# A change to a kernel

A Trainium2 kernel in Tile for eight cores. Each change is traced through the code before it is run; then its result is given, and at the end why.

## The inputs

From the reference program:

~~~python
kernel_name = 'mk_macaron_d1_jaxref_r8_393d83'
_drawn_inputs = setup_float32
def setup_float32(seed: int=0):
    np.random.seed(seed)
    _w = jnp.asarray
    def _L0_attn_setup():
        import math
        import jax, jax.numpy as jnp
        import numpy as np
        BATCH, LENGTH, D_MODEL, D_STATE = (8, 256, 128, 64)
        DT_MIN, DT_MAX = (0.001, 0.1)
        key = jax.random.key(0)
        k1, k2, k3, k4 = jax.random.split(key, 4)
        x = jax.random.normal(k1, (BATCH, LENGTH, D_MODEL), dtype=jnp.float32)
        log_dt = jax.random.uniform(k2, (D_MODEL,), dtype=jnp.float32) * (math.log(DT_MAX) - math.log(DT_MIN)) + math.log(DT_MIN)
        scale = 1.0 / math.sqrt(D_STATE)
        B = jax.random.normal(k3, (D_MODEL, D_STATE), dtype=jnp.float32) * scale
        C = jax.random.normal(k4, (D_MODEL, D_STATE), dtype=jnp.float32) * scale
        D = jnp.ones((D_MODEL,), dtype=jnp.float32)
        return {'x': x, 'log_dt': log_dt, 'B': B, 'C': C, 'D': D}
    _L0_attn_in = _L0_attn_setup()
    def _L0_ffn_setup():
        import jax, jax.numpy as jnp
        import numpy as np
        N_EMBD = 128
        N_EXPERTS = 8
        TOP_K = 2
        B, T = (4, 256)
        key = jax.random.key(0)
        ks = jax.random.split(key, 8)
        C, E, H = (N_EMBD, N_EXPERTS, 4 * N_EMBD)
        s_in = 1.0 / np.sqrt(C)
        s_hid = 1.0 / np.sqrt(H)
        x = jax.random.normal(ks[0], (B, T, C), dtype=jnp.float32)
        W1 = jax.random.uniform(ks[1], (E, C, H), minval=-s_in, maxval=s_in, dtype=jnp.float32)
        b1 = jax.random.uniform(ks[2], (E, H), minval=-s_in, maxval=s_in, dtype=jnp.float32)
        W2 = jax.random.uniform(ks[3], (E, H, C), minval=-s_hid, maxval=s_hid, dtype=jnp.float32)
        b2 = jax.random.uniform(ks[4], (E, C), minval=-s_hid, maxval=s_hid, dtype=jnp.float32)
        Wg = jax.random.uniform(ks[5], (C, E), minval=-s_in, maxval=s_in, dtype=jnp.float32)
        bg = jax.random.uniform(ks[6], (E,), minval=-s_in, maxval=s_in, dtype=jnp.float32)
        return {'x': x, 'W1': W1, 'b1': b1, 'W2': W2, 'b2': b2, 'Wg': Wg, 'bg': bg}
    _L0_ffn_in = _L0_ffn_setup()
    _d = {'L0_attn_x': _L0_attn_in['x'], 'L0_attn_log_dt': _L0_attn_in['log_dt'], 'L0_attn_B': _L0_attn_in['B'], 'L0_attn_C': _L0_attn_in['C'], 'L0_attn_D': _L0_attn_in['D'], 'L0_ffn_W1': _L0_ffn_in['W1'], 'L0_ffn_b1': _L0_ffn_in['b1'], 'L0_ffn_W2': _L0_ffn_in['W2'], 'L0_ffn_b2': _L0_ffn_in['b2'], 'L0_ffn_Wg': _L0_ffn_in['Wg'], 'L0_ffn_bg': _L0_ffn_in['bg']}
    _x0 = _d['L0_attn_x']
    _d['L0_attn_x'] = jax.random.normal(jax.random.fold_in(jax.random.key(0), 1), (16, 256, 128), dtype=_x0.dtype)
    del _x0
    return _d
def setup_float32(seed=0):
    import zlib
    import numpy as np
    out = dict(_drawn_inputs(seed))
    spreads = {'L0_attn_D': (1.0, 0.2)}
    factors = {'L0_attn_log_dt': 64.0,
     'L0_attn_B': 64.0,
     'L0_attn_C': 64.0,
     'L0_ffn_b1': 5.063,
     'L0_ffn_b2': 4.234}
    for name, (base, spread) in spreads.items():
        noise = np.random.default_rng([zlib.crc32(name.encode()), seed]).standard_normal(out[name].shape)
        drawn = base * np.exp(spread * noise) if base else spread * noise
        out[name] = jnp.asarray(drawn.astype(out[name].dtype))
    for name, factor in factors.items():
        out[name] = (out[name] * factor).astype(out[name].dtype)
    return out
def setup_inputs():
    return {k: jnp.asarray(v).astype(jnp.bfloat16) for k, v in setup_float32(0).items()}
~~~

## The kernel

This version passes the check below.

~~~python
import numpy as np
import ml_dtypes
from concourse import mybir
from concourse.masks import make_identity
BF = mybir.dt.bfloat16
F32 = mybir.dt.float32
ACT = mybir.ActivationFunctionType
OP = mybir.AluOpType
CORES = ("core_a", "core_b", "hbm")
E, H, C, L = 8, 512, 128, 256
SHIFT = 0.25
EPS = 1e-5
def input_shard_spec():
    return {
        "L0_attn_x": (CORES, None, None),
        "L0_attn_log_dt": (CORES,),
        "L0_attn_B": (CORES, None),
        "L0_attn_C": (CORES, None),
        "L0_attn_D": (CORES,),
    }
def _tables():
    p = np.arange(128)
    m = np.arange(128)
    fw = np.zeros((128, 2, 4, 128))
    iv = np.zeros((128, 4, 2, 128))
    for i in range(2):
        t = 2 * p + i
        for q in range(4):
            f = (q % 2) * 128 + m
            ang = np.pi * ((np.outer(t, 2 * f + 1)) % 1024) / 512.0
            val = np.cos(ang) if q < 2 else -np.sin(ang)
            fw[:, i, q, :] = val
            iv[:, q, i, :] = val.T / 256.0
    return fw.astype(ml_dtypes.bfloat16), iv.astype(ml_dtypes.bfloat16)
def _ap(h):
    return h[tuple(slice(None) for _ in h.shape)]
def kernel(tc, ins, outs):
    nc = tc.nc
    x_d = _ap(ins["L0_attn_x"])
    out_d = _ap(outs[0])
    fw_np, iv_np = _tables()
    fw_d = nc.inline_tensor(fw_np, name="dft_fw")
    iv_d = nc.inline_tensor(iv_np, name="dft_iv")
    with (
        tc.sbuf_pool(name="const", bufs=1) as cp,
        tc.sbuf_pool(name="work", bufs=2) as wp,
        tc.sbuf_pool(name="hbuf", bufs=3) as hp,
        tc.psum_pool(name="ph", bufs=2) as php,
        tc.psum_pool(name="py", bufs=2) as pyp,
        tc.psum_pool(name="pm", bufs=2) as pmp,
    ):
        x_sb = cp.tile([128, 2, 2, 128], BF, name="x_sb")
        ldt = cp.tile([8, 2], BF, name="ldt")
        b_sb = cp.tile([8, 2, 64], BF, name="b_sb")
        c_sb = cp.tile([8, 2, 64], BF, name="c_sb")
        d_sb = cp.tile([1, 16], BF, name="d_sb")
        wg_sb = cp.tile([128, 8], BF, name="wg_sb")
        bg_sb = cp.tile([1, 8], BF, name="bg_sb")
        b1_sb = cp.tile([1, E, H], BF, name="b1_sb")
        b2_sb = cp.tile([8, 128], BF, name="b2_sb")
        GR = [(0, 1), (1, 2), (2, 4), (4, 8)]
        w1r = [cp.tile([128, hi - lo, H], BF, name=f"w1r{lo}") for lo, hi in GR]
        w2s = [cp.tile([128, hi - lo, 4, 128], BF, name=f"w2s{lo}") for lo, hi in GR]
        fw = cp.tile([128, 2, 4, 128], BF, name="fw")
        iv = cp.tile([128, 4, 2, 128], BF, name="iv")
        grp = {e: (g, e - lo) for g, (lo, hi) in enumerate(GR) for e in range(lo, hi)}
        w1_d = _ap(ins["L0_ffn_W1"])
        w2_d = _ap(ins["L0_ffn_W2"])
        def load_w1(eng, g):
            lo, hi = GR[g]
            eng.dma_start(out=w1r[g][:], in_=w1_d[lo:hi].rearrange("e c h -> c e h"))
        def load_w2(eng, g):
            lo, hi = GR[g]
            eng.dma_start(out=w2s[g][:], in_=w2_d[lo:hi].rearrange("e (p k) c -> p e k c", k=4))
        nc.sync.dma_start(out=x_sb[:], in_=x_d.rearrange("b (p i) c -> p b i c", i=2))
        nc.scalar.dma_start(out=b1_sb[:], in_=_ap(ins["L0_ffn_b1"])[None, :, :])
        nc.gpsimd.dma_start(out=wg_sb[:], in_=_ap(ins["L0_ffn_Wg"]))
        nc.gpsimd.dma_start(out=bg_sb[:], in_=_ap(ins["L0_ffn_bg"])[None, :])
        nc.gpsimd.dma_start(out=ldt[:], in_=_ap(ins["L0_attn_log_dt"]).rearrange("(h d) -> d h", h=2))
        nc.gpsimd.dma_start(out=b_sb[:], in_=_ap(ins["L0_attn_B"]).rearrange("(h d) n -> d h n", h=2))
        nc.gpsimd.dma_start(out=c_sb[:], in_=_ap(ins["L0_attn_C"]).rearrange("(h d) n -> d h n", h=2))
        nc.gpsimd.dma_start(out=d_sb[:], in_=_ap(ins["L0_attn_D"])[None, :])
        nc.gpsimd.dma_start(out=b2_sb[:], in_=_ap(ins["L0_ffn_b2"]))
        load_w1(nc.sync, 0)
        load_w2(nc.scalar, 0)
        load_w1(nc.sync, 1)
        load_w2(nc.scalar, 1)
        load_w1(nc.sync, 2)
        load_w2(nc.sync, 2)
        nc.sync.dma_start(out=fw[:], in_=_ap(fw_d))
        load_w1(nc.sync, 3)
        load_w2(nc.sync, 3)
        nc.sync.dma_start(out=iv[:], in_=_ap(iv_d))
        idf = cp.tile([128, 128], F32, name="idf")
        make_identity(nc, idf[:])
        idf = idf[:]
        idb = cp.tile([128, 128], BF, name="idb")
        nc.vector.tensor_copy(idb[:], idf)
        cen = cp.tile([128, 128], BF, name="cen")
        nc.vector.tensor_scalar(cen[:], idf, -1.0 / 128, None, op0=OP.add)
        posr = cp.tile([1, 128], BF, name="posr")
        nc.vector.memset(posr[:], 1.0 / (128 * SHIFT))
        negs = cp.tile([128, 128], BF, name="negs")
        nc.vector.memset(negs[:], -SHIFT)
        oner = cp.tile([1, 128], BF, name="oner")
        nc.vector.memset(oner[:], 1.0)
        nhalf = cp.tile([128, 4], F32, name="nhalf")
        nc.vector.memset(nhalf[:], -0.5)
        iota8 = cp.tile([128, 8], F32, name="iota8")
        nc.gpsimd.iota(iota8[:], pattern=[[1, 8]], base=0, channel_multiplier=0, allow_small_or_imprecise_dtypes=True)
        np1 = cp.tile([8, 2, 64], F32, name="np1")
        nc.gpsimd.iota(np1[:], pattern=[[0, 2], [1, 64]], base=1, channel_multiplier=0, allow_small_or_imprecise_dtypes=True)
        kk = cp.tile([128, 2, 128], F32, name="kk")
        nc.gpsimd.iota(kk[:], pattern=[[1, 2], [2, 128]], base=0, channel_multiplier=0, allow_small_or_imprecise_dtypes=True)
        kk_sb = kk[:].rearrange("a i p -> a (i p)")
        pg = pmp.tile([128, 8], F32, tag="m", name="pg")
        nc.tensor.matmul(pg[:], negs[:], wg_sb[:], start=True, stop=False)
        nc.tensor.matmul(pg[:], oner[:], bg_sb[:], start=False, stop=True)
        bgb = cp.tile([128, 8], F32, name="bgb")
        nc.vector.tensor_copy(bgb[:], pg[:])
        w1p = [cp.tile([128, 4, 128], BF, name=f"w1p{e}") for e in range(E)]
        def prep_w1(e):
            g, o = grp[e]
            pr = pmp.tile([128, H], F32, tag="m", name="pr")
            nc.tensor.matmul(pr[:], cen[:], w1r[g][:, o, :], start=True, stop=False)
            nc.tensor.matmul(pr[:], posr[:], b1_sb[:, e, :], start=False, stop=True)
            src = pr[:].rearrange("c (p k) -> c k p", k=4)
            if e % 2 == 0:
                nc.vector.tensor_copy(w1p[e][:], src)
            else:
                nc.scalar.copy(w1p[e][:], src)
        kh = cp.tile([128, 4, 16], BF, name="kh")
        khall = cp.tile([128, 8, 4, 16], BF, name="khall")
        ka = cp.tile([128, 4, 8, 16], BF, name="ka")
        kb = cp.tile([128, 4, 8, 16], BF, name="kb")
        def ssm_kernel():
            dt = wp.tile([8, 2], F32, name="dt")
            nc.scalar.activation(dt[:], ldt[:], ACT.Exp)
            nc.vector.tensor_scalar(dt[:], dt[:], -0.5, None, op0=OP.mult)
            z = wp.tile([8, 2, 64], F32, name="z")
            nc.vector.tensor_tensor(z[:], np1[:], dt[:].unsqueeze(2).to_broadcast([8, 2, 64]), op=OP.mult)
            ia = wp.tile([8, 128], F32, name="ia")
            nc.vector.reciprocal(ia[:], np1[:].rearrange("d h n -> d (h n)"))
            ez = wp.tile([8, 128], F32, name="ez")
            th = wp.tile([8, 128], F32, name="th")
            zf = z[:].rearrange("d h n -> d (h n)")
            nc.scalar.activation(ez[:], zf, ACT.Exp)
            nc.scalar.activation(th[:], zf, ACT.Tanh, scale=0.5)
            cb = wp.tile([8, 128], F32, name="cb")
            nc.vector.scalar_tensor_tensor(cb[:], ez[:], 1.0, th[:], op0=OP.add, op1=OP.mult)
            nc.vector.scalar_tensor_tensor(cb[:], cb[:], -2.0, ia[:], op0=OP.mult, op1=OP.mult)
            nc.vector.tensor_tensor(cb[:], cb[:], b_sb[:].rearrange("d h n -> d (h n)"), op=OP.mult)
            nc.vector.tensor_tensor(cb[:], cb[:], c_sb[:].rearrange("d h n -> d (h n)"), op=OP.mult)
            lz = wp.tile([8, 128], F32, name="lz")
            nc.vector.tensor_scalar(lz[:], zf, float(np.log(1e-10)), None, op0=OP.max)
            pt = pmp.tile([128, 16], F32, tag="m", name="pt")
            nc.tensor.transpose(pt[:, 0:8], lz[:], idf[0:8, 0:8])
            nc.tensor.transpose(pt[:, 8:16], cb[:], idf[0:8, 0:8])
            lt = wp.tile([128, 8], F32, name="lt")
            nc.vector.tensor_copy(lt[:], pt[:, 0:8])
            cbt = wp.tile([128, 8, 2], BF, name="cbt")
            nc.vector.memset(cbt[:], 0.0)
            nc.vector.tensor_copy(cbt[0:64, :, 0], pt[0:64, 8:16])
            nc.vector.tensor_copy(cbt[64:128, :, 1], pt[64:128, 8:16])
            pw = cp.tile([128, 8, 256], BF, name="pw")
            for g in range(2):
                ar = wp.tile([128, 4, 256], F32, tag="ar", name="ar")
                nc.gpsimd.tensor_tensor(ar[:], kk_sb.unsqueeze(1).to_broadcast([128, 4, 256]),
                                        lt[:, 4 * g:4 * g + 4].unsqueeze(2).to_broadcast([128, 4, 256]), op=OP.mult)
                nc.scalar.activation(pw[:, 4 * g:4 * g + 4, :], ar[:], ACT.Exp)
            pk = pmp.tile([128, 2, 2, 8], F32, tag="m", name="pk")
            for i in range(2):
                for d in range(8):
                    nc.tensor.matmul(pk[:, i, :, d], pw[:, d, 128 * i:128 * i + 128], cbt[:, d, :], start=True, stop=True)
            ks = wp.tile([128, 2, 16], BF, name="ks")
            nc.vector.tensor_copy(ks[:], pk[:].rearrange("p i h d -> p i (h d)"))
            nc.vector.tensor_tensor(ks[0:1, 0, :], pk[0:1, 0].rearrange("p h d -> p (h d)"), d_sb[:], op=OP.add)
            pf = pmp.tile([128, 4, 16], F32, tag="m", name="pf")
            for q in range(4):
                for i in range(2):
                    nc.tensor.matmul(pf[:, q, :], fw[:, i, q, :], ks[:, i, :], start=(i == 0), stop=(i == 1))
            nc.vector.tensor_copy(kh[:], pf[:])
            with tc.collective(replica_groups=[list(range(8))], shared_outs=[khall[:]], sems=1) as cc:
                (recv,) = cc.sems
                cc.remote_dma_broadcast_einops(khall[:].rearrange("p r q d -> p r (q d)"), kh[:].rearrange("p q d -> p (q d)"),
                                               remote_sem=recv, repeat="R p f -> S p R f")
                cc.wait_inc(recv, 16, acquire=[khall[:]])
            v = khall[:].rearrange("p r q d -> p q r d")
            nc.gpsimd.tensor_copy(ka[:, 0:2], v[:, 0:2])
            nc.gpsimd.tensor_copy(ka[:, 2:4], v[:, 0:2])
            nc.gpsimd.tensor_copy(kb[:, 0:2], v[:, 2:4])
            nc.gpsimd.tensor_scalar(kb[:, 2:4], v[:, 2:4], -1.0, None, op0=OP.mult)
        def layer_norm(src, tagp):
            st = wp.tile([128, 2, 6], F32, tag="st", name="st")
            mv = wp.tile([128, 2, 2], F32, tag="mv", name="mv")
            for i in range(2):
                nc.vector.bn_stats(st[:, i, :], src[:, i, :])
                nc.vector.bn_aggr(mv[:, i, :], st[:, i, :])
            ve = wp.tile([128, 2], F32, tag="ve", name="ve")
            nc.gpsimd.tensor_scalar(ve[:], mv[:, :, 1], EPS, None, op0=OP.add)
            rs = wp.tile([128, 2], F32, tag="rs", name="rs")
            nc.gpsimd.tensor_tensor(rs[:], ve[:], nhalf[:, 0:2], op=OP.pow)
            xn = wp.tile([128, 2, 128], BF, tag="xn", name="xn")
            for i in range(2):
                nc.vector.tensor_scalar(xn[:, i, :], src[:, i, :], mv[:, i, 0:1], rs[:, i:i + 1], op0=OP.subtract, op1=OP.mult)
            return xn
        def ln_gate(src):
            xn = layer_norm(src, "f")
            pt = pmp.tile([128, 256], BF, tag="m", name="ptx")
            for i in range(2):
                nc.tensor.transpose(pt[:, 128 * i:128 * i + 128], xn[:, i, :], idb[:])
            xT = wp.tile([128, 256], BF, tag="xT", name="xT")
            nc.scalar.activation(xT[:], pt[:], ACT.Copy, bias=SHIFT)
            plg = pmp.tile([128, 2, 8], F32, tag="m", name="plg")
            for i in range(2):
                nc.tensor.matmul(plg[:, i, :], xT[:, 128 * i:128 * i + 128], wg_sb[:], start=True, stop=True)
            lg = wp.tile([128, 2, 8], F32, tag="lg", name="lg")
            nc.vector.tensor_tensor(lg[:], plg[:], bgb[:].unsqueeze(1).to_broadcast([128, 2, 8]), op=OP.add)
            m8 = wp.tile([128, 2, 8], F32, tag="m8", name="m8")
            ix = wp.tile([128, 2, 8], mybir.dt.uint32, tag="ix", name="ix")
            for i in range(2):
                nc.vector.max(m8[:, i, :], lg[:, i, :])
            for i in range(2):
                nc.vector.max_index(ix[:, i, :], m8[:, i, :], lg[:, i, :])
            df = wp.tile([128, 2, 8], F32, tag="df", name="df")
            nc.vector.tensor_tensor(df[:], m8[:], m8[:, :, 0:1].to_broadcast([128, 2, 8]), op=OP.subtract)
            ex = wp.tile([128, 2, 8], F32, tag="ex", name="ex")
            nc.scalar.activation(ex[:], df[:], ACT.Exp)
            sm = wp.tile([128, 2], F32, tag="sm", name="sm")
            nc.vector.reduce_sum(sm[:], ex[:], axis=mybir.AxisListType.X)
            rc = wp.tile([128, 2], F32, tag="rc", name="rc")
            nc.vector.reciprocal(rc[:], sm[:])
            dp = wp.tile([128, 2], F32, tag="dp", name="dp")
            nc.vector.scalar_tensor_tensor(dp[:], ex[:, :, 1], -1.0, rc[:], op0=OP.add, op1=OP.mult)
            tp = wp.tile([128, 2], F32, tag="tp", name="tp")
            nc.scalar.activation(tp[:], dp[:], ACT.Tanh, scale=-0.5)
            w12 = wp.tile([128, 2, 2], F32, tag="w12", name="w12")
            nc.vector.tensor_scalar(w12[:, :, 0], tp[:], 0.25, 0.25, op0=OP.mult, op1=OP.add)
            nc.vector.tensor_scalar(w12[:, :, 1], tp[:], -0.25, 0.25, op0=OP.mult, op1=OP.add)
            eq = wp.tile([128, 2, 2, 8], F32, tag="eq", name="eq")
            nc.vector.tensor_tensor(eq[:], iota8[:].unsqueeze(1).unsqueeze(1).to_broadcast([128, 2, 2, 8]),
                                    ix[:, :, 0:2].unsqueeze(3).to_broadcast([128, 2, 2, 8]), op=OP.is_equal)
            nc.vector.tensor_tensor(eq[:], eq[:], w12[:].unsqueeze(3).to_broadcast([128, 2, 2, 8]), op=OP.mult)
            ww = wp.tile([128, 2, 8], F32, tag="ww", name="ww")
            nc.vector.tensor_tensor(ww[:], eq[:, :, 0], eq[:, :, 1], op=OP.add)
            pwT = pmp.tile([8, 256], F32, tag="m", name="pwT")
            for i in range(2):
                nc.tensor.transpose(pwT[:, 128 * i:128 * i + 128], ww[:, i, :], idf)
            wT = wp.tile([8, 256], BF, tag="wT", name="wT")
            nc.scalar.copy(wT[:], pwT[:])
            pb = pmp.tile([128, 2, 128], F32, tag="m", name="pb")
            for i in range(2):
                nc.tensor.matmul(pb[:, i, :], wT[:, 128 * i:128 * i + 128], b2_sb[:], start=True, stop=True)
            acc = wp.tile([128, 2, 128], F32, tag="acc", name="acc")
            nc.vector.tensor_tensor(acc[:], pb[:], src, op=OP.add)
            return xT, ww, acc
        def experts(state, last):
            xT, ww, acc = state
            for e in range(E):
                ph = php.tile([128, 4, 256], F32, tag="h", name="ph")
                for k in range(4):
                    nc.tensor.matmul(ph[:, k, :], w1p[e][:, k, :], xT[:], start=True, stop=True)
                h = hp.tile([128, 4, 256], BF, tag="hb", name="h")
                nc.scalar.activation(h[:], ph[:], ACT.Relu)
                py = pyp.tile([128, 2, 128], F32, tag="y", name="py")
                g, o = grp[e]
                for i in range(2):
                    for k in range(4):
                        nc.tensor.matmul(py[:, i, :], h[:, k, 128 * i:128 * i + 128], w2s[g][:, o, k, :],
                                         start=(k == 0), stop=(k == 3))
                if e == E - 1 and last is not None:
                    nxt = last
                else:
                    nxt = wp.tile([128, 2, 128], F32, tag=f"acc{e % 2}", name="nxt")[:]
                for i in range(2):
                    nc.vector.scalar_tensor_tensor(nxt[:, i, :], py[:, i, :], ww[:, i, e:e + 1], acc[:, i, :], op0=OP.mult, op1=OP.add)
                acc = nxt
            return acc
        def conv(src):
            xn = layer_norm(src, "c")
            px = pmp.tile([128, 4, 128], F32, tag="m", name="px")
            for q in range(4):
                for i in range(2):
                    nc.tensor.matmul(px[:, q, :], fw[:, i, q, :], xn[:, i, :], start=(i == 0), stop=(i == 1))
            ya = wp.tile([128, 4, 128], BF, tag="ya", name="ya")
            yb = wp.tile([128, 4, 128], BF, tag="yb", name="yb")
            pxf = px[:]
            kaf = ka[:].rearrange("p q r d -> p q (r d)")
            kbf = kb[:].rearrange("p q r d -> p q (r d)")
            nc.vector.tensor_tensor(ya[:], pxf, kaf, op=OP.mult)
            nc.vector.tensor_tensor(yb[:, 2:4], pxf[:, 0:2], kbf[:, 0:2], op=OP.mult)
            nc.vector.tensor_tensor(yb[:, 0:2], pxf[:, 2:4], kbf[:, 2:4], op=OP.mult)
            yy = wp.tile([128, 4, 128], BF, tag="yy", name="yy")
            nc.vector.tensor_tensor(yy[:], ya[:], yb[:], op=OP.add)
            po = pmp.tile([128, 2, 128], F32, tag="m", name="po")
            for i in range(2):
                for q in range(4):
                    nc.tensor.matmul(po[:, i, :], iv[:, q, i, :], yy[:, q, :], start=(q == 0), stop=(q == 3))
            x2 = wp.tile([128, 2, 128], F32, tag="x2", name="x2")
            nc.vector.tensor_tensor(x2[:], po[:], src, op=OP.add)
            return x2[:]
        ob = [cp.tile([128, 2, 128], BF, name=f"ob{b}") for b in range(2)]
        oa = [cp.tile([128, 8, 256], BF, name=f"oa{b}") for b in range(2)]
        def send(b):
            with tc.collective(replica_groups=[list(range(8))], shared_outs=[oa[b][:]], sems=1) as cc:
                (recv,) = cc.sems
                cc.remote_dma_broadcast_einops(oa[b][:], ob[b][:].rearrange("p i c -> p (i c)"), remote_sem=recv, repeat="R p f -> S p R f")
                cc.wait_inc(recv, 16, acquire=[oa[b][:]])
            nc.sync.dma_start(out=out_d.rearrange("(r b) (p i) c -> b p r (i c)", b=2, i=2)[b], in_=oa[b][:])
        s0 = ln_gate(x_sb[:, 0])
        for e in range(E):
            prep_w1(e)
        ssm_kernel()
        s1 = ln_gate(x_sb[:, 1])
        x1 = experts(s0, None)
        t0 = ln_gate(conv(x1))
        x1 = experts(s1, None)
        t1 = ln_gate(conv(x1))
        experts(t0, ob[0][:])
        send(0)
        experts(t1, ob[1][:])
        send(1)
~~~

## The check

Each version is built for the chip and then run in the instruction-level simulator with its race detector on. The run must end, and the outputs must be finite and agree with the reference within bounds. A version can fail by a data race, a semaphore race, a deadlock, NaN or inf, wrong values, a read of memory that it has not written, or a refusal by the build. The simulator fills memory that was never written with NaN and refuses most reads of bytes that still belong to an earlier tile. Tile gives a tile its slot at its first write; tiles of one tag take their slots in the order in which the code first writes them, while other ready work may be reordered; a deadlock over slots is found when the kernel is built.

## Change 1, to the kernel above

~~~diff
--- before.py
+++ after.py
@@ -74,26 +74,25 @@
             eng.dma_start(out=w2s[g][:], in_=w2_d[lo:hi].rearrange("e (p k) c -> p e k c", k=4))
         nc.sync.dma_start(out=x_sb[:], in_=x_d.rearrange("b (p i) c -> p b i c", i=2))
         nc.scalar.dma_start(out=b1_sb[:], in_=_ap(ins["L0_ffn_b1"])[None, :, :])
-        nc.gpsimd.dma_start(out=wg_sb[:], in_=_ap(ins["L0_ffn_Wg"]))
-        nc.gpsimd.dma_start(out=bg_sb[:], in_=_ap(ins["L0_ffn_bg"])[None, :])
-        nc.gpsimd.dma_start(out=ldt[:], in_=_ap(ins["L0_attn_log_dt"]).rearrange("(h d) -> d h", h=2))
-        nc.gpsimd.dma_start(out=b_sb[:], in_=_ap(ins["L0_attn_B"]).rearrange("(h d) n -> d h n", h=2))
-        nc.gpsimd.dma_start(out=c_sb[:], in_=_ap(ins["L0_attn_C"]).rearrange("(h d) n -> d h n", h=2))
-        nc.gpsimd.dma_start(out=d_sb[:], in_=_ap(ins["L0_attn_D"])[None, :])
-        nc.gpsimd.dma_start(out=b2_sb[:], in_=_ap(ins["L0_ffn_b2"]))
         load_w1(nc.sync, 0)
-        load_w2(nc.scalar, 0)
+        nc.scalar.dma_start(out=wg_sb[:], in_=_ap(ins["L0_ffn_Wg"]))
+        load_w2(nc.sync, 0)
+        nc.scalar.dma_start(out=ldt[:], in_=_ap(ins["L0_attn_log_dt"]).rearrange("(h d) -> d h", h=2))
         load_w1(nc.sync, 1)
-        load_w2(nc.scalar, 1)
+        nc.scalar.dma_start(out=b_sb[:], in_=_ap(ins["L0_attn_B"]).rearrange("(h d) n -> d h n", h=2))
+        nc.sync.dma_start(out=c_sb[:], in_=_ap(ins["L0_attn_C"]).rearrange("(h d) n -> d h n", h=2))
+        load_w2(nc.sync, 1)
         load_w1(nc.sync, 2)
         load_w2(nc.sync, 2)
         nc.sync.dma_start(out=fw[:], in_=_ap(fw_d))
         load_w1(nc.sync, 3)
         load_w2(nc.sync, 3)
         nc.sync.dma_start(out=iv[:], in_=_ap(iv_d))
-        idf = cp.tile([128, 128], F32, name="idf")
-        make_identity(nc, idf[:])
-        idf = idf[:]
+        idft = cp.tile([128, 128], F32, name="idft")
+        idf = idft[:]
+        nc.vector.memset(idf, 0.0)
+        nc.gpsimd.affine_select(out=idf, in_=idf, compare_op=OP.not_equal, fill=1.0, base=0,
+                                pattern=[[-1, 128]], channel_multiplier=1)
         idb = cp.tile([128, 128], BF, name="idb")
         nc.vector.tensor_copy(idb[:], idf)
         cen = cp.tile([128, 128], BF, name="cen")
@@ -108,17 +107,22 @@
         nc.vector.memset(nhalf[:], -0.5)
         iota8 = cp.tile([128, 8], F32, name="iota8")
         nc.gpsimd.iota(iota8[:], pattern=[[1, 8]], base=0, channel_multiplier=0, allow_small_or_imprecise_dtypes=True)
-        np1 = cp.tile([8, 2, 64], F32, name="np1")
-        nc.gpsimd.iota(np1[:], pattern=[[0, 2], [1, 64]], base=1, channel_multiplier=0, allow_small_or_imprecise_dtypes=True)
-        kk = cp.tile([128, 2, 128], F32, name="kk")
-        nc.gpsimd.iota(kk[:], pattern=[[1, 2], [2, 128]], base=0, channel_multiplier=0, allow_small_or_imprecise_dtypes=True)
-        kk_sb = kk[:].rearrange("a i p -> a (i p)")
-        pg = pmp.tile([128, 8], F32, tag="m", name="pg")
-        nc.tensor.matmul(pg[:], negs[:], wg_sb[:], start=True, stop=False)
-        nc.tensor.matmul(pg[:], oner[:], bg_sb[:], start=False, stop=True)
+        np1 = cp.tile([8, 64], F32, name="np1")
+        nc.gpsimd.iota(np1[:], pattern=[[1, 64]], base=1, channel_multiplier=0, allow_small_or_imprecise_dtypes=True)
+        kk = cp.tile([128, 128], F32, name="kk")
+        nc.gpsimd.iota(kk[:], pattern=[[2, 128]], base=0, channel_multiplier=0, allow_small_or_imprecise_dtypes=True)
+        ia = cp.tile([8, 64], F32, name="ia")
+        nc.vector.reciprocal(ia[:], np1[:])
+        nc.gpsimd.dma_start(out=bg_sb[:], in_=_ap(ins["L0_ffn_bg"])[None, :])
+        nc.gpsimd.dma_start(out=b2_sb[:], in_=_ap(ins["L0_ffn_b2"]))
+        nc.gpsimd.dma_start(out=d_sb[:], in_=_ap(ins["L0_attn_D"])[None, :])
         bgb = cp.tile([128, 8], F32, name="bgb")
-        nc.vector.tensor_copy(bgb[:], pg[:])
         w1p = [cp.tile([128, 4, 128], BF, name=f"w1p{e}") for e in range(E)]
+        def gate_bias():
+            pg = pmp.tile([128, 8], F32, tag="m", name="pg")
+            nc.tensor.matmul(pg[:], negs[:], wg_sb[:], start=True, stop=False)
+            nc.tensor.matmul(pg[:], oner[:], bg_sb[:], start=False, stop=True)
+            nc.vector.tensor_copy(bgb[:], pg[:])
         def prep_w1(e):
             g, o = grp[e]
             pr = pmp.tile([128, H], F32, tag="m", name="pr")
@@ -136,45 +140,59 @@
         def ssm_kernel():
             dt = wp.tile([8, 2], F32, name="dt")
             nc.scalar.activation(dt[:], ldt[:], ACT.Exp)
-            nc.vector.tensor_scalar(dt[:], dt[:], -0.5, None, op0=OP.mult)
+            yield
             z = wp.tile([8, 2, 64], F32, name="z")
-            nc.vector.tensor_tensor(z[:], np1[:], dt[:].unsqueeze(2).to_broadcast([8, 2, 64]), op=OP.mult)
-            ia = wp.tile([8, 128], F32, name="ia")
-            nc.vector.reciprocal(ia[:], np1[:].rearrange("d h n -> d (h n)"))
+            nc.vector.scalar_tensor_tensor(z[:], np1[:].unsqueeze(1).to_broadcast([8, 2, 64]), -0.5,
+                                           dt[:].unsqueeze(2).to_broadcast([8, 2, 64]), op0=OP.mult, op1=OP.mult)
+            zf = z[:].rearrange("d h n -> d (h n)")
+            lz = wp.tile([8, 128], F32, name="lz")
+            nc.vector.tensor_scalar(lz[:], zf, float(np.log(1e-10)), None, op0=OP.max)
+            ca = wp.tile([8, 2, 64], F32, name="ca")
+            nc.vector.tensor_tensor(ca[:], b_sb[:], c_sb[:], op=OP.mult)
+            nc.vector.scalar_tensor_tensor(ca[:], ca[:], -2.0, ia[:].unsqueeze(1).to_broadcast([8, 2, 64]), op0=OP.mult, op1=OP.mult)
             ez = wp.tile([8, 128], F32, name="ez")
             th = wp.tile([8, 128], F32, name="th")
-            zf = z[:].rearrange("d h n -> d (h n)")
             nc.scalar.activation(ez[:], zf, ACT.Exp)
             nc.scalar.activation(th[:], zf, ACT.Tanh, scale=0.5)
+            yield
             cb = wp.tile([8, 128], F32, name="cb")
             nc.vector.scalar_tensor_tensor(cb[:], ez[:], 1.0, th[:], op0=OP.add, op1=OP.mult)
-            nc.vector.scalar_tensor_tensor(cb[:], cb[:], -2.0, ia[:], op0=OP.mult, op1=OP.mult)
-            nc.vector.tensor_tensor(cb[:], cb[:], b_sb[:].rearrange("d h n -> d (h n)"), op=OP.mult)
-            nc.vector.tensor_tensor(cb[:], cb[:], c_sb[:].rearrange("d h n -> d (h n)"), op=OP.mult)
-            lz = wp.tile([8, 128], F32, name="lz")
-            nc.vector.tensor_scalar(lz[:], zf, float(np.log(1e-10)), None, op0=OP.max)
+            nc.vector.tensor_tensor(cb[:], cb[:], ca[:].rearrange("d h n -> d (h n)"), op=OP.mult)
+            yield
             pt = pmp.tile([128, 16], F32, tag="m", name="pt")
             nc.tensor.transpose(pt[:, 0:8], lz[:], idf[0:8, 0:8])
             nc.tensor.transpose(pt[:, 8:16], cb[:], idf[0:8, 0:8])
-            lt = wp.tile([128, 8], F32, name="lt")
-            nc.vector.tensor_copy(lt[:], pt[:, 0:8])
-            cbt = wp.tile([128, 8, 2], BF, name="cbt")
+            lt = wp.tile([128, 16], F32, name="lt")
+            nc.vector.tensor_copy(lt[:], pt[:])
+            ar = wp.tile([128, 8, 128], F32, name="ar")
+            pw = wp.tile([128, 8, 128], BF, name="pw")
+            for g in range(2):
+                nc.gpsimd.tensor_tensor(ar[:, 4 * g:4 * g + 4], kk[:].unsqueeze(1).to_broadcast([128, 4, 128]),
+                                        lt[:, 4 * g:4 * g + 4].unsqueeze(2).to_broadcast([128, 4, 128]), op=OP.mult)
+            yield
+            el = wp.tile([128, 8], F32, name="el")
+            nc.scalar.activation(el[:], lt[:, 0:8], ACT.Exp)
+            cbt = wp.tile([128, 2, 8, 2], BF, name="cbt")
             nc.vector.memset(cbt[:], 0.0)
-            nc.vector.tensor_copy(cbt[0:64, :, 0], pt[0:64, 8:16])
-            nc.vector.tensor_copy(cbt[64:128, :, 1], pt[64:128, 8:16])
-            pw = cp.tile([128, 8, 256], BF, name="pw")
+            for h in range(2):
+                r = slice(64 * h, 64 * h + 64)
+                nc.vector.tensor_copy(cbt[r, 0, :, h], lt[r, 8:16])
+                nc.vector.tensor_tensor(cbt[r, 1, :, h], lt[r, 8:16], el[r, :], op=OP.mult)
+            yield
+            yield
             for g in range(2):
-                ar = wp.tile([128, 4, 256], F32, tag="ar", name="ar")
-                nc.gpsimd.tensor_tensor(ar[:], kk_sb.unsqueeze(1).to_broadcast([128, 4, 256]),
-                                        lt[:, 4 * g:4 * g + 4].unsqueeze(2).to_broadcast([128, 4, 256]), op=OP.mult)
-                nc.scalar.activation(pw[:, 4 * g:4 * g + 4, :], ar[:], ACT.Exp)
+                nc.scalar.activation(pw[:, 4 * g:4 * g + 4], ar[:, 4 * g:4 * g + 4], ACT.Exp)
+                yield
+            yield
             pk = pmp.tile([128, 2, 2, 8], F32, tag="m", name="pk")
-            for i in range(2):
-                for d in range(8):
-                    nc.tensor.matmul(pk[:, i, :, d], pw[:, d, 128 * i:128 * i + 128], cbt[:, d, :], start=True, stop=True)
+            for d in range(8):
+                for i in range(2):
+                    nc.tensor.matmul(pk[:, i, :, d], pw[:, d, :], cbt[:, i, d, :], start=True, stop=True)
             ks = wp.tile([128, 2, 16], BF, name="ks")
             nc.vector.tensor_copy(ks[:], pk[:].rearrange("p i h d -> p i (h d)"))
             nc.vector.tensor_tensor(ks[0:1, 0, :], pk[0:1, 0].rearrange("p h d -> p (h d)"), d_sb[:], op=OP.add)
+            yield
+            yield
             pf = pmp.tile([128, 4, 16], F32, tag="m", name="pf")
             for q in range(4):
                 for i in range(2):
@@ -190,27 +208,37 @@
             nc.gpsimd.tensor_copy(ka[:, 2:4], v[:, 0:2])
             nc.gpsimd.tensor_copy(kb[:, 0:2], v[:, 2:4])
             nc.gpsimd.tensor_scalar(kb[:, 2:4], v[:, 2:4], -1.0, None, op0=OP.mult)
-        def layer_norm(src, tagp):
+        def layer_norm(src, res):
             st = wp.tile([128, 2, 6], F32, tag="st", name="st")
             mv = wp.tile([128, 2, 2], F32, tag="mv", name="mv")
             for i in range(2):
                 nc.vector.bn_stats(st[:, i, :], src[:, i, :])
+            for i in range(2):
                 nc.vector.bn_aggr(mv[:, i, :], st[:, i, :])
             ve = wp.tile([128, 2], F32, tag="ve", name="ve")
             nc.gpsimd.tensor_scalar(ve[:], mv[:, :, 1], EPS, None, op0=OP.add)
             rs = wp.tile([128, 2], F32, tag="rs", name="rs")
             nc.gpsimd.tensor_tensor(rs[:], ve[:], nhalf[:, 0:2], op=OP.pow)
+            yield
+            yield
+            yield
             xn = wp.tile([128, 2, 128], BF, tag="xn", name="xn")
             for i in range(2):
                 nc.vector.tensor_scalar(xn[:, i, :], src[:, i, :], mv[:, i, 0:1], rs[:, i:i + 1], op0=OP.subtract, op1=OP.mult)
-            return xn
-        def ln_gate(src):
-            xn = layer_norm(src, "f")
+            res["xn"] = xn
+            yield
+        def ln_xt(src, res):
+            yield from layer_norm(src, res)
+            xn = res["xn"]
             pt = pmp.tile([128, 256], BF, tag="m", name="ptx")
             for i in range(2):
                 nc.tensor.transpose(pt[:, 128 * i:128 * i + 128], xn[:, i, :], idb[:])
             xT = wp.tile([128, 256], BF, tag="xT", name="xT")
             nc.scalar.activation(xT[:], pt[:], ACT.Copy, bias=SHIFT)
+            res["xT"] = xT
+            yield
+        def gate(src, res):
+            xT = res["xT"]
             plg = pmp.tile([128, 2, 8], F32, tag="m", name="plg")
             for i in range(2):
                 nc.tensor.matmul(plg[:, i, :], xT[:, 128 * i:128 * i + 128], wg_sb[:], start=True, stop=True)
@@ -220,85 +248,125 @@
             ix = wp.tile([128, 2, 8], mybir.dt.uint32, tag="ix", name="ix")
             for i in range(2):
                 nc.vector.max(m8[:, i, :], lg[:, i, :])
-            for i in range(2):
-                nc.vector.max_index(ix[:, i, :], m8[:, i, :], lg[:, i, :])
             df = wp.tile([128, 2, 8], F32, tag="df", name="df")
             nc.vector.tensor_tensor(df[:], m8[:], m8[:, :, 0:1].to_broadcast([128, 2, 8]), op=OP.subtract)
+            yield
             ex = wp.tile([128, 2, 8], F32, tag="ex", name="ex")
             nc.scalar.activation(ex[:], df[:], ACT.Exp)
+            for i in range(2):
+                nc.vector.max_index(ix[:, i, :], m8[:, i, :], lg[:, i, :])
+            eq = wp.tile([128, 2, 2, 8], F32, tag="eq", name="eq")
+            nc.vector.tensor_tensor(eq[:], iota8[:].unsqueeze(1).unsqueeze(1).to_broadcast([128, 2, 2, 8]),
+                                    ix[:, :, 0:2].unsqueeze(3).to_broadcast([128, 2, 2, 8]), op=OP.is_equal)
+            yield
             sm = wp.tile([128, 2], F32, tag="sm", name="sm")
             nc.vector.reduce_sum(sm[:], ex[:], axis=mybir.AxisListType.X)
             rc = wp.tile([128, 2], F32, tag="rc", name="rc")
             nc.vector.reciprocal(rc[:], sm[:])
             dp = wp.tile([128, 2], F32, tag="dp", name="dp")
             nc.vector.scalar_tensor_tensor(dp[:], ex[:, :, 1], -1.0, rc[:], op0=OP.add, op1=OP.mult)
+            yield
             tp = wp.tile([128, 2], F32, tag="tp", name="tp")
             nc.scalar.activation(tp[:], dp[:], ACT.Tanh, scale=-0.5)
+            yield
             w12 = wp.tile([128, 2, 2], F32, tag="w12", name="w12")
             nc.vector.tensor_scalar(w12[:, :, 0], tp[:], 0.25, 0.25, op0=OP.mult, op1=OP.add)
             nc.vector.tensor_scalar(w12[:, :, 1], tp[:], -0.25, 0.25, op0=OP.mult, op1=OP.add)
-            eq = wp.tile([128, 2, 2, 8], F32, tag="eq", name="eq")
-            nc.vector.tensor_tensor(eq[:], iota8[:].unsqueeze(1).unsqueeze(1).to_broadcast([128, 2, 2, 8]),
-                                    ix[:, :, 0:2].unsqueeze(3).to_broadcast([128, 2, 2, 8]), op=OP.is_equal)
             nc.vector.tensor_tensor(eq[:], eq[:], w12[:].unsqueeze(3).to_broadcast([128, 2, 2, 8]), op=OP.mult)
             ww = wp.tile([128, 2, 8], F32, tag="ww", name="ww")
             nc.vector.tensor_tensor(ww[:], eq[:, :, 0], eq[:, :, 1], op=OP.add)
+            res["ww"] = ww
+            yield
             pwT = pmp.tile([8, 256], F32, tag="m", name="pwT")
             for i in range(2):
                 nc.tensor.transpose(pwT[:, 128 * i:128 * i + 128], ww[:, i, :], idf)
             wT = wp.tile([8, 256], BF, tag="wT", name="wT")
-            nc.scalar.copy(wT[:], pwT[:])
+            nc.vector.tensor_copy(wT[:], pwT[:])
+            yield
             pb = pmp.tile([128, 2, 128], F32, tag="m", name="pb")
             for i in range(2):
                 nc.tensor.matmul(pb[:, i, :], wT[:, 128 * i:128 * i + 128], b2_sb[:], start=True, stop=True)
             acc = wp.tile([128, 2, 128], F32, tag="acc", name="acc")
             nc.vector.tensor_tensor(acc[:], pb[:], src, op=OP.add)
-            return xT, ww, acc
-        def experts(state, last):
-            xT, ww, acc = state
-            for e in range(E):
-                ph = php.tile([128, 4, 256], F32, tag="h", name="ph")
-                for k in range(4):
-                    nc.tensor.matmul(ph[:, k, :], w1p[e][:, k, :], xT[:], start=True, stop=True)
-                h = hp.tile([128, 4, 256], BF, tag="hb", name="h")
-                nc.scalar.activation(h[:], ph[:], ACT.Relu)
-                py = pyp.tile([128, 2, 128], F32, tag="y", name="py")
-                g, o = grp[e]
-                for i in range(2):
-                    for k in range(4):
-                        nc.tensor.matmul(py[:, i, :], h[:, k, 128 * i:128 * i + 128], w2s[g][:, o, k, :],
-                                         start=(k == 0), stop=(k == 3))
-                if e == E - 1 and last is not None:
-                    nxt = last
-                else:
-                    nxt = wp.tile([128, 2, 128], F32, tag=f"acc{e % 2}", name="nxt")[:]
-                for i in range(2):
-                    nc.vector.scalar_tensor_tensor(nxt[:, i, :], py[:, i, :], ww[:, i, e:e + 1], acc[:, i, :], op0=OP.mult, op1=OP.add)
-                acc = nxt
-            return acc
-        def conv(src):
-            xn = layer_norm(src, "c")
+            res["acc"] = acc
+            yield
+        def conv(src, res):
+            yield from layer_norm(src, res)
+            xn = res["xn"]
             px = pmp.tile([128, 4, 128], F32, tag="m", name="px")
             for q in range(4):
                 for i in range(2):
                     nc.tensor.matmul(px[:, q, :], fw[:, i, q, :], xn[:, i, :], start=(i == 0), stop=(i == 1))
+            yield
             ya = wp.tile([128, 4, 128], BF, tag="ya", name="ya")
             yb = wp.tile([128, 4, 128], BF, tag="yb", name="yb")
-            pxf = px[:]
             kaf = ka[:].rearrange("p q r d -> p q (r d)")
             kbf = kb[:].rearrange("p q r d -> p q (r d)")
-            nc.vector.tensor_tensor(ya[:], pxf, kaf, op=OP.mult)
-            nc.vector.tensor_tensor(yb[:, 2:4], pxf[:, 0:2], kbf[:, 0:2], op=OP.mult)
-            nc.vector.tensor_tensor(yb[:, 0:2], pxf[:, 2:4], kbf[:, 2:4], op=OP.mult)
+            nc.vector.tensor_tensor(ya[:], px[:], kaf, op=OP.mult)
+            yield
+            nc.vector.tensor_tensor(yb[:, 2:4], px[:, 0:2], kbf[:, 0:2], op=OP.mult)
+            nc.vector.tensor_tensor(yb[:, 0:2], px[:, 2:4], kbf[:, 2:4], op=OP.mult)
+            yield
             yy = wp.tile([128, 4, 128], BF, tag="yy", name="yy")
             nc.vector.tensor_tensor(yy[:], ya[:], yb[:], op=OP.add)
+            yield
             po = pmp.tile([128, 2, 128], F32, tag="m", name="po")
             for i in range(2):
                 for q in range(4):
                     nc.tensor.matmul(po[:, i, :], iv[:, q, i, :], yy[:, q, :], start=(q == 0), stop=(q == 3))
+            yield
             x2 = wp.tile([128, 2, 128], F32, tag="x2", name="x2")
             nc.vector.tensor_tensor(x2[:], po[:], src, op=OP.add)
-            return x2[:]
+            res["x2"] = x2[:]
+        def experts(res, last, lag, first=False, side=None):
+            xT = res["xT"]
+            hs = {}
+            for step in range(E + lag):
+                e = step
+                if e < E:
+                    ph = php.tile([128, 4, 256], F32, tag="h", name="ph")
+                    for k in range(4):
+                        nc.tensor.matmul(ph[:, k, :], w1p[e][:, k, :], xT[:], start=True, stop=True)
+                    hs[e] = hp.tile([128, 4, 256], BF, tag="hb", name="h")
+                    nc.scalar.activation(hs[e][:], ph[:], ACT.Relu)
+                    yield
+                    if first and e + 2 < E:
+                        prep_w1(e + 2)
+                e = step - lag
+                if e >= 0:
+                    while "acc" not in res:
+                        next(side)
+                    acc = res["acc"][:] if e == 0 else res["nxt"]
+                    py = pyp.tile([128, 2, 128], F32, tag="y", name="py")
+                    g, o = grp[e]
+                    for i in range(2):
+                        for k in range(4):
+                            nc.tensor.matmul(py[:, i, :], hs[e][:, k, 128 * i:128 * i + 128], w2s[g][:, o, k, :],
+                                             start=(k == 0), stop=(k == 3))
+                    if e == E - 1 and last is not None:
+                        nxt = last
+                    else:
+                        nxt = wp.tile([128, 2, 128], F32, tag=f"acc{e % 2}", name="nxt")[:]
+                    for i in range(2):
+                        nc.vector.scalar_tensor_tensor(nxt[:, i, :], py[:, i, :], res["ww"][:, i, e:e + 1], acc[:, i, :], op0=OP.mult, op1=OP.add)
+                    res["nxt"] = nxt
+                    yield
+        def chain(*gens):
+            for g in gens:
+                yield from g
+        def lazy(f, *args):
+            yield from f(*args)
+        def run(main, *sides):
+            sides = list(sides)
+            for _ in main:
+                for s in list(sides):
+                    if next(s, "end") == "end":
+                        sides.remove(s)
+            return sides
+        def drain(gens):
+            for g in gens:
+                for _ in g:
+                    pass
         ob = [cp.tile([128, 2, 128], BF, name=f"ob{b}") for b in range(2)]
         oa = [cp.tile([128, 8, 256], BF, name=f"oa{b}") for b in range(2)]
         def send(b):
@@ -307,16 +375,34 @@
                 cc.remote_dma_broadcast_einops(oa[b][:], ob[b][:].rearrange("p i c -> p (i c)"), remote_sem=recv, repeat="R p f -> S p R f")
                 cc.wait_inc(recv, 16, acquire=[oa[b][:]])
             nc.sync.dma_start(out=out_d.rearrange("(r b) (p i) c -> b p r (i c)", b=2, i=2)[b], in_=oa[b][:])
-        s0 = ln_gate(x_sb[:, 0])
-        for e in range(E):
-            prep_w1(e)
-        ssm_kernel()
-        s1 = ln_gate(x_sb[:, 1])
-        x1 = experts(s0, None)
-        t0 = ln_gate(conv(x1))
-        x1 = experts(s1, None)
-        t1 = ln_gate(conv(x1))
-        experts(t0, ob[0][:])
-        send(0)
-        experts(t1, ob[1][:])
-        send(1)
+        def side2(src, res):
+            yield from conv(src, res)
+            yield from ln_xt(res["x2"], res)
+            res["go"] = True
+            yield from gate(res["x2"], res)
+        EN = mybir.EngineType
+        with tc.manual_schedule(engines={EN.PE, EN.Activation, EN.DVE}):
+            ssm = ssm_kernel()
+            r0, r1 = {}, {}
+            next(ssm)
+            prep_w1(0)
+            head = ln_xt(x_sb[:, 0], r0)
+            next(head)
+            prep_w1(1)
+            for _ in head:
+                next(ssm)
+            gate_bias()
+            g0 = gate(x_sb[:, 0], r0)
+            left = run(experts(r0, None, 3, True, g0), g0, ssm, chain(ln_xt(x_sb[:, 1], r1), lazy(gate, x_sb[:, 1], r1)))
+            drain(left)
+            q0, q1 = {}, {}
+            left = run(experts(r1, None, 1), side2(r0["nxt"], q0))
+            while "xT" not in q0:
+                next(left[0])
+            left2 = run(experts(q0, ob[0][:], 1, False, left[0] if left else None), *left, side2(r1["nxt"], q1))
+            send(0)
+            while "xT" not in q1:
+                next(left2[0])
+            left3 = run(experts(q1, ob[1][:], 1, False, left2[0] if left2 else None), *left2)
+            drain(left3)
+            send(1)
~~~

### Trace

1. Hunks in order.
- DMA hunk: seven small loads move between the gpsimd, scalar and sync queues. `load_w2` for groups 0 and 1 moves to sync. `make_identity` becomes a `memset` plus `affine_select` on `idft`.
- Constants: `np1` is now [8,64] and `kk` [128,128]. `ia` is computed once in `cp`. `pg` moves into `gate_bias()`.
- `ssm_kernel` becomes a generator. `ar` and `pw` are [128,8,128] in `wp`. `cbt` gains an axis for odd lags, filled with the help of `el`.
- `layer_norm`, `ln_xt`, `gate` and `conv` become generators with a `res` dictionary.
- `experts` gets `lag`, `first` and `side`. It touches tags "h", "hb", "y", "acc0/1", and "m" through `prep_w1`.
- The driver: `run`, `drain`, `side2`, and `tc.manual_schedule(engines={EN.PE, EN.Activation, EN.DVE})`.
- The pool lines are outside every hunk: `tc.sbuf_pool(name="hbuf", bufs=3)`, `ph`, `py` and `pm` with `bufs=2`.

2. Loads. Are all tiles still loaded? `wg_sb`, `ldt`, `b_sb` are on scalar; `c_sb` on sync; `bg_sb`, `b2_sb`, `d_sb` on gpsimd; `b1_sb` unchanged. All closed.

3. Identity. `memset(idf, 0.0)` writes all 128x128 elements. `affine_select` keeps 0 where p - j != 0 and fills 1.0 on the diagonal, in SBUF on gpsimd, which is legal. `idf` is the access pattern that later lines use. Closed.

4. SSM values. `z` = np1 * -0.5 * dt, as before. `ca` = b*c*(-2)*ia, and `cb` = (ez+1)*th*ca, the same product. The position is 2p + i. `pw` = exp(2p*l), and the i=1 half of `cbt` carries `el` = exp(l), so pw*el = exp((2p+1)*l). `kk` has step 2 over 128, which matches. `lt` is now [128,16] and copies all of `pt`, whose columns 0:8 and 8:16 are both written. The gpsimd product reads `lt` in SBUF, not PSUM. Slices at partitions 0 and 64 match between both inputs and the output. Closed on values.

5. Space. `ar` is 8*128*4 = 4096 bytes per buffer, the old size. `pw` falls from one 4096-byte tile in `cp` to 2048 bytes twice. PSUM: "h" is 4 KiB, so 2 banks times 2; "y" 1 bank times 2; "m" 1 bank times 2; 8 in all, unchanged. Closed.

6. Generator counts before the first `run`. `layer_norm` yields 4 times (three plain, one after `xn`) and `ln_xt` once more. `next(head)` takes the first; `for _ in head` takes four, advancing `ssm` to its fifth yield (after `cbt`). So `xT` is in `r0`, and `gate_bias()` follows.

7. `gate` yields: 1 after `df`, 2 after `eq`, 3 after `dp`, 4 after `tp`, 5 after `ww`, 6 after `wT`, 7 after `acc`. In the first `run`, `g0` advances once per yield of `experts(r0, None, 3, True, g0)`.
- Step 0: `ph` matmuls, ReLU into h0, yield. `g0` to 1. Then `prep_w1(2)`.
- Step 1: ReLU into h1, yield. `g0` to 2 (`ex` on ScalarE), ssm's first `pw` exp. Then `prep_w1(3)`.
- Step 2: ReLU into h2, yield. `g0` to 3 (`dp`), second `pw` exp. Then `prep_w1(4)`.
- Step 3: `ph` matmuls, ReLU into h3, yield. `g0` to 4: `nc.scalar.activation(tp[:], dp[:], ACT.Tanh, scale=-0.5)`. Then `prep_w1(5)`, and only now e = 0 with `while "acc" not in res: next(side)`.

8. Does h3 have a slot at step 3? Tag "hb" has 3 slots, held by h0, h1 and h2. The first write of h3 takes the slot of h0, which is free only after its readers, the eight matmuls into `py` for e = 0. Those come later in the code than h3's ReLU. That alone is no cycle, since writer and readers are on different engines: the ReLU on ScalarE may wait while TensorE gets to `py`. The question is what TensorE must do before it.

9. TensorE order after `ph` of step 3: `prep_w1(5)` (`pr`), then the `while` loop drives `g0` through 5, 6 and 7. That emits the `pwT` transposes and the `pb` matmuls, and only then come the `py` matmuls of e = 0. `pwT` reads `ww`; `ww` reads `eq` after the product with `w12`; `w12` reads `tp`. And `tp` stands on ScalarE behind the ReLU into h3, by step 7. The circle is:
- ReLU into h3 waits for `py` of e = 0 (slot of h0);
- `py` of e = 0 stands behind the `pwT` transposes on TensorE;
- `pwT` waits for `ww`, hence for `tp`;
- `tp` stands behind the ReLU into h3 on ScalarE.
The Trainium skill's PSUM page describes the ScalarE queue as strict FIFO, and its TensorE page lets only LDWEIGHTS be pulled ahead while MATMULs keep program order. So neither engine slips out of the circle once this order is emitted.

10. Could the scheduler put `tp` ahead of the ReLU? In the earlier version ready work could be reordered, and `tp` needs only `dp`. Here the whole region is under `tc.manual_schedule` naming PE, Activation and DVE. Its body is not printed, but its name and the hand-placed `yield`s have one reading: those three engines keep the order of the code. Under that reading the circle is certain.

11. A second circle at the same point. `prep_w1(5)` takes a slot of tag "m", and since 5 is odd its evacuation is `nc.scalar.copy(w1p[e][:], src)`, also behind the ReLU into h3. The next "m" tiles are `pwT` and `pb`; with two slots, `pb` takes the slot of `pr`. So `pb` on TensorE waits for a ScalarE copy behind the ReLU, which waits for `py` behind `pb`. The same missing fourth "hb" slot is the cause.

12. Does Python tracing fail earlier? Run 1 has 16 main yields; `ssm` needs 7 more advances and the chain 12, so both end. In run 2, `side2` gives 9 + 5 + 7 = 21 yields against 16 main yields, so `left` is not empty and `xT` is set at the 14th. Run 3 leaves `side2` of q1 likewise. `left[0]` and `left2[0]` exist. No exception.

13. The later calls use lag 1: at step 1, h0 and h1 are live, two of three slots. In run 3, step 1 puts `tp` behind the ReLU of h1, which needs no slot held by an unread tile. No circle there; the fault belongs to lag 3 alone.

14. Weighing. Loads, identity, SSM algebra and space close. The lag of 3 asks for four live `h` tiles from a pool of three, while the gate that must precede the first `py` has its Tanh behind the fourth ReLU. That is met on every schedule that honours the manual order, and slot cycles are found at the build. The forecast is a deadlock; the remaining chance rests on `manual_schedule` being looser than its name.

Verdict before the run: it deadlocks (chance of passing: 5 in 100).

### Result

The version deadlocked.

~~~text
concourse.bass_interp.DeadlockException: Deadlock detected!
Tile h_330 (needed by I-331, InstActivation from kernel.py::331) is waiting for a slot of tag 'hb' of pool 'hbuf' (bufs=3); all of that tag's slots are held by h_262, h_294, h_312.
If the tiles on a line above must be live at the same time, raise bufs= for their tag or give some of them another tag.
Core 0, ins I-333, InstActivation from kernel.py::270 deadlocked waiting for instruction I-331, InstActivation from kernel.py::331 to start in instruction I-333
Core 0, ins I-340, InstTensorCopy from kernel.py::135 deadlocked waiting for instruction I-333, InstActivation from kernel.py::270 to start in instruction I-340
Core 0, ins I-342, InstTensorScalarPtr from kernel.py::273 deadlocked waiting for instruction I-333, InstActivation from kernel.py::270 to complete in instruction I-342
Core 0, ins I-343, InstTensorScalarPtr from kernel.py::274 deadlocked waiting for instruction I-333, InstActivation from kernel.py::270 to complete in instruction I-343
Core 0, ins I-343, InstTensorScalarPtr from kernel.py::274 deadlocked waiting for instruction I-342, InstTensorScalarPtr from kernel.py::273 to start in instruction I-343
Core 0, ins I-344, InstTensorTensor from kernel.py::275 deadlocked waiting for instruction I-342, InstTensorScalarPtr from kernel.py::273 to complete in instruction I-344
Core 0, ins I-344, InstTensorTensor from kernel.py::275 deadlocked waiting for instruction I-343, InstTensorScalarPtr from kernel.py::274 to complete in instruction I-344
Core 0, ins I-346, InstTensorTensor from kernel.py::277 deadlocked waiting for instruction I-344, InstTensorTensor from kernel.py::275 to complete in instruction I-346
Core 0, ins I-348, InstMatmult from kernel.py::282 deadlocked waiting for instruction I-346, InstTensorTensor from kernel.py::277 to complete in instruction I-348
Core 0, ins I-349, InstMatmult from kernel.py:
~~~

## Trying a fix

Steps 8 to 10 found this: h_330 is h3, h_262, h_294 and h_312 are h0 to h2 in tag 'hb', I-331 is the fourth ReLU, and I-333 is the Tanh into `tp`. The pool must supply lag + 1 = 4 slots; a smaller lag would undo the change.

~~~diff
--- before.py
+++ after.py
@@ -45,5 +45,5 @@
         tc.sbuf_pool(name="const", bufs=1) as cp,
         tc.sbuf_pool(name="work", bufs=2) as wp,
-        tc.sbuf_pool(name="hbuf", bufs=3) as hp,
+        tc.sbuf_pool(name="hbuf", bufs=4) as hp,
         tc.psum_pool(name="ph", bufs=2) as php,
         tc.psum_pool(name="py", bufs=2) as pyp,
~~~

With four slots h3 starts at once, and h4 needs h0, whose `py` matmuls now precede it in the code; every later `hb` wait points backward too. The extra slot costs 2048 bytes per partition. Tag "m" tiles are read before the next is opened, except `px` in `conv`, beside which no other "m" tile falls. The `acc1` tile held for `conv` leaves one slot, enough for the expert chain. Numerical bounds and a hidden race remain the risk. Chance of passing: 88 in 100.

The patched version passed the check.

The run confirms that a fourth "hb" slot removes the wait and uncovers no second fault; the patched version was not run on a chip. The patch cures the fault for the check and keeps lag 3, giving up 2048 bytes per partition. The try's "a smaller lag would undo the change" says too much: lag 2 in the first call would shorten the overlap, and by the code three slots would carry it. Its exception for `px` alone misses `po` in `conv`: a `yield` stands between the matmuls into `po` and the addition into `x2` that reads it. By the code no other "m" tile is opened in that gap either.

## Why change 1 failed

A write of a tile that needs a slot waits for the last reader of the slot's holder. With fewer slots than tiles written before the first of them is read, a write must wait for that reader. This closes a circle where the reader, or something it waits for, is queued behind the write, as `tp` is here. By `e = step - lag` the count of such tiles is lag + 1. In the original kernel `ln_gate` was issued whole before `experts`, and each `h` was consumed in its own iteration, so neither a gate instruction nor an unread older `h` stood in the way.

On a chip. The build stops while the instructions are being ordered, so no program exists and nothing reaches a chip.

The trace in hindsight. The forecast was right, by the right cause. Steps 8 and 9 decided it, and they hold.

Step 1 is false in "seven small loads move between the gpsimd, scalar and sync queues": four change queue, and `bg_sb`, `b2_sb` and `d_sb` stay on gpsimd.

Step 10 rested on the unprinted `tc.manual_schedule`; the "to start" waits bear it out for ScalarE and VectorE, while the printed part of the message shows none for TensorE.

Step 11's "`pb` takes the slot of `pr`" is a guess: slots come from a free pool, and `pwT`'s could be free by then. I-340, likely `prep_w1(5)`'s copy, does wait behind `tp`. The patched version keeps these lines and runs, so they are no fault once the ReLU has a slot.

Step 12's "the chain 12" counts the chain's yields; it ends at its 13th advance, still within the 16.

Step 13's count for lag 1 follows from the code, but neither run tests it with three slots: the failing version stopped in the first call, and the patched one has four.

To carry over. When a software-pipelined loop under a hand-ordered schedule gains a lag, count the tiles written before the first reader (here lag + 1) against `bufs`. Then check whether anything that reader depends on is queued behind the write that lacks a slot.
